# A change to a kernel

A Trainium2 kernel in raw Bass. Each change is traced through the code before it is run; then its result is given, and at the end why.

## The inputs

From the reference program:

~~~python
kernel_name = 'mk_adaln_ffn_d2_seqx_r8_8e9ffb'
~~~

The reference program's inputs, by name, type and shape:

~~~text
x: float32 [128, 32, 128]
cond_8: float32 [128, 8]
L0_cond_W_base: float32 [128, 128]
L0_cond_b_base: float32 [128]
L0_cond_As: float32 [8, 16, 128]
L0_cond_Bs: float32 [8, 128, 16]
L0_ffn_kernel: bfloat16 [128, 128]
L0_ffn_input_scale: float32 [1]
L0_ffn_kernel_scale: float32 [1]
L0_ffn_bias: bfloat16 [128]
L1_cond_weight: float32 [8, 128, 128]
L1_cond_mask: float32 [128, 128]
L1_cond_bias: float32 [128]
L1_ffn_ln1_g: float32 [128]
L1_ffn_ln1_b: float32 [128]
L1_ffn_ln2_g: float32 [128]
L1_ffn_ln2_b: float32 [128]
L1_ffn_wq: float32 [128, 128]
L1_ffn_bq: float32 [128]
L1_ffn_wk: float32 [128, 128]
L1_ffn_bk: float32 [128]
L1_ffn_wv: float32 [128, 128]
L1_ffn_bv: float32 [128]
L1_ffn_wo: float32 [128, 128]
L1_ffn_bo: float32 [128]
L1_ffn_gate_w: float32 [128, 8]
L1_ffn_gate_b: float32 [8]
L1_ffn_w1: float32 [8, 128, 512]
L1_ffn_b1: float32 [8, 512]
L1_ffn_w2: float32 [8, 512, 128]
L1_ffn_b2: float32 [8, 128]
~~~

## The kernel

This version passes the check below. Parts that the changes do not touch are left out, as marked.

~~~python
from contextlib import ExitStack
import numpy as np
import concourse.bass as bass
from concourse import mybir
F32 = mybir.dt.float32
BF16 = mybir.dt.bfloat16
U32 = mybir.dt.uint32
ALU = mybir.AluOpType
ACT = mybir.ActivationFunctionType
AX = mybir.AxisListType
P = 128
B, S, H = 128, 32, 128
N_TOK = B * S
# ... lines 14 to 17 left out
E, F = 8, 512
EPS = 1e-5
CHUNK = 512
NC = N_TOK // CHUNK
CB = CHUNK // S
NG = CHUNK // P
GB = P // S
HQ = 4
NI = H // 32
FB = F // P
# ... lines 28 to 39 stand in the diff
    [("lora_a", H), ("w_base", H), ("lora_b", H), ("lora_w", B), ("b_base", 1), ("s_in", 1), ("s_k", 1)],
    [("mask_o", 16), ("y_rep", B), ("mix_w", G * H), ("mix_mask", G * H)],
# ... lines 42 to 48 stand in the diff
def build(nc, x_t, packs, w1, kernel8, bias8, out):
    ctx = ExitStack()
    with ctx:
        def sb(name, shape, dt=F32):
            return ctx.enter_context(nc.sbuf_tensor(name, shape, dt))
        names = """in0 in1 in2 in3 in8 consts mix_masked setup setup2 bias8_out bias_mm x_in0 x_in1
            h_mm hs u_mm u_out uv uvs pow2 guard gv q8 y_mm y_out yb2 x1 ybd wb_mm wb_out
# ... lines 56 to 63 stand in the diff
                return
            eng.wait_ge(sem[name], value)
        def wait_turn(eng, name, s, u, turns):
            wait(eng, f"{name}{u}", (16 // turns) * (s - u) + 16)
# ... lines 68 to 70 left out
        col = {}
# ... lines 72 to 89 left out
        upper_b = sb("upper_b", [P, P], BF16)
        pad = sb("pad", [P, ROW])
        base = sb("base", [P, 2, E])
# ... lines 93 to 119 left out
        hn_t = sb("hn_t", [P, CHUNK])
# ... lines 121 to 132 left out
        o_t = sb("o_t", [P, NG, GB, S])
# ... lines 134 to 138 left out
        hn2_t = sb("hn2_t", [P, CHUNK])
        lg = sb("lg", [P, NG, E])
        lmax = sb("lmax", [P, NG])
        oh = sb("oh", [P, NG, E])
        oh_b = sb("oh_b", [P, NG, E], BF16)
        pos = sb("pos", [P, NG, E])
        slot_f = sb("slot_f", [P, NG])
# ... lines 146 to 158 stand in the diff
        mid = [sb(f"mid{n}", [P, FB, P]) for n in range(2)]
        res = [sb(f"res{n}", [P, H]) for n in range(4)]
        ob = [sb(f"ob{n}", [P, H]) for n in range(4)]
        id_u = [sb(f"id_u{n}", [P, 1], U32) for n in range(4)]
        so = ctx.enter_context(nc.psum_tensor("so", [P, 4, 512], F32))
        dn = [ctx.enter_context(nc.psum_tensor(f"d{n}", [P, 512], F32)) for n in range(4)]
        routed = nc.dram_tensor("routed", [(E + 1) * REGION, ROW], F32).ap()
        def groups(ap):
# ... lines 167 to 172 stand in the diff
            done = sem["setup"]
# ... lines 174 to 202 left out
        def setup2_dve(dve):
            done = sem["setup2"]
            dve.wait_ge(sem["in2"], 16)
            dve.tensor_scalar(bv_b[:, :], ones_b[:, :], col["bv"], None, ALU.mult).then_inc(done, 1)
            dve.tensor_scalar(bk_mask[:, :], col["mask_h"], col["bk"], None, ALU.mult).then_inc(done, 1)
            dve.tensor_copy(upper_b[:, :], col["upper"]).then_inc(done, 1)
# ... lines 209 to 371 stand in the diff
                wait(pool, "fin", s - 3)
                wait(pool, f"stored{u}", 4 * (s - u))
# ... lines 374 to 391 stand in the diff
            if between:
                between(eng)
# ... lines 394 to 403 left out
        def _(sp):
# ... lines 405 to 407 left out
            def iteration(a, n, j, m, p):
                if a is not None:
                    wait(sp, "x1", a - 1)
                    sp.dma_start(xb[:, p, :], x_t[:, bass.ds(a * CHUNK, CHUNK)]).then_inc(sem[f"x_in{p}"], 16)
# ... lines 412 to 422 stand in the diff
                    mm = pe.matmul(dn[MIX_BANK[k]][:, u * 256:(u + 1) * 256], col["mix_w"][:, blk * P:(blk + 1) * P],
                                   ybd[:, :, :].rearrange("p o b -> p (o b)"), start=True, stop=True)
                mm.then_inc(sem["wb_mm"], 1)
# ... lines 426 to 444 left out
            def iteration(a, n, j, m, p):
# ... lines 446 to 457 left out
                if m is not None:
# ... lines 459 to 464 stand in the diff
                    mm.then_inc(sem["wo_mm"], 1)
                if j is not None:
                    wait(pe, "o_t", j)
                    wait(pe, "q_out", j + 1)
# ... lines 469 to 474 stand in the diff
                    if m is not None:
                        wait(pe, "o_t", m + 1)
# ... lines 477 to 491 left out
                if m is not None:
                    wait(pe, "hn2", NG * (m + 1))
                    wait(pe, "xp", m + 1)
                    for g in range(NG):
                        mm = pe.transpose(dn[3][:, g * P:(g + 1) * P], rows[:, g, 0:H], col["ident"])
# ... lines 497 to 502 stand in the diff
                    wait(pe, "wb_out", 4 * a + 1)
                    mix(a, 2)
                    if m is not None:
                        wait(pe, "hn2_t", m + 1)
                    elif n is not None:
                        wait(pe, "v_out", n)
# ... lines 509 to 529 stand in the diff
                    wait(pe, "y_out", a if a is not None else NC)
                    for g in range(NG):
                        mm = pe.transpose(dn[2][:, g * P:(g + 1) * P], hn[:, g * P:(g + 1) * P], col["ident"])
# ... lines 533 to 535 left out
                if n is not None:
# ... lines 537 to 540 left out
                    for g in range(NG):
                        mm = pe.transpose(dn[3][:, g * P:(g + 1) * P], x1[:, q, g * P:(g + 1) * P], col["ident"])
                    mm.then_inc(sem["x1_tr"], 1)
                    wait(pe, "hn_t", n + 1)
# ... lines 545 to 557 stand in the diff
                    if m is not None:
                        wait(pe, "slot", 5 * m + 2)
                    pe.matmul(dn[0][:, :], col["wq"], hn_t[:, :], start=True, stop=True).then_inc(sem["qkv_mm"], 1)
# ... lines 561 to 570 left out
                if n is not None:
                    wait(pe, "x1_tok", n + 1)
                    for g in range(NG):
                        mm = pe.matmul(dn[3][:, g * P:(g + 1) * P], hn_t[:, g * P:(g + 1) * P], col["wv"],
                                       start=True, stop=True)
                    mm.then_inc(sem["qkv_mm"], 1)
# ... lines 577 to 591 stand in the diff
                    act.activation(pr[:, i, :], pr[:, i, :], ACT.Exp, scale=float(D) ** -0.5).then_inc(sem["sexp"], 1)
# ... lines 593 to 598 left out
            def iteration(a, n, j, m, p):
                q = 1 - p
                if a is not None:
# ... lines 602 to 607 left out
                    wait(act, "gv", a)
# ... lines 609 to 614 stand in the diff
                    for g in range(NG):
                        act.activation(rows[:, g, 0:H], xp[:, g * P:(g + 1) * P], ACT.Identity,
                                       bias=nmr2[:, g:g + 1], scale=rs2[:, 1, g:g + 1]).then_inc(sem["hn2"], 1)
                if j is not None:
                    exponentials(j, range(1, 2))
                if a is not None:
# ... lines 621 to 626 stand in the diff
                    act.activation(hn2_t[:, :], dn[3][:, :], ACT.Identity, bias=col["ln2_b"],
# ... lines 628 to 633 stand in the diff
                    wait(act, "nmr1", n + 1)
# ... lines 635 to 662 left out
                if a is not None:
                    wait(act, "y_mm", a + 1)
                    wait(act, "yb2", a)
                    act.activation(yb[:, :], dn[2][:, :], ACT.Copy, scale=s_out[:, 0:1]).then_inc(sem["y_out"], 1)
                if j is not None:
                    wait(act, "pv_mm", j + 1)
# ... lines 669 to 674 stand in the diff
                    act.activation(v[:, :, :], groups(dn[3][:, :]), ACT.Copy).then_inc(sem["v_out"], 1)
            def between(act):
                act.wait_ge(sem["setup2"], 5)
            act.wait_ge(sem["in8"], 32)
# ... lines 679 to 688 stand in the diff
                wait(dve, signal, 2 * NG * count + NG)
                hold(dve, "held_dve")
                for g in range(NG):
# ... lines 692 to 698 stand in the diff
                wait(dve, "pick", 6 * m + 2)
                dve.tensor_tensor(oh[:, :, :], lg[:, :, :], lmax[:, :].unsqueeze(2).to_broadcast([P, NG, E]),
# ... lines 701 to 707 left out
                dve.tensor_tensor(oh_b[:, :, :], lg[:, :, :], lmax[:, :].unsqueeze(2).to_broadcast([P, NG, E]),
                                  ALU.is_equal).then_inc(sem["pick"], 1)
# ... lines 710 to 718 stand in the diff
                wait(dve, "slot", 5 * m + 3)
                dve.tensor_reduce(slot_f[:, :], pos[:, :, :], AX.X, ALU.add).then_inc(sem["slot"], 1)
                wait(dve, "slot", 5 * m + 4)
                wait(dve, "scattered", 16 * NG * m)
                dve.tensor_copy(slot[:, :], slot_f[:, :]).then_inc(sem["slot"], 1)
# ... lines 724 to 743 left out
            def iteration(a, n, j, m, p):
# ... lines 745 to 755 left out
                if m is not None:
                    other_head(m, 3)
                    wait(dve, "diag", 3 * (m + 1))
                    wait(dve, "rt_mm", m + 1)
# ... lines 760 to 766 stand in the diff
                    wait(dve, "resid", m)
                    wait(dve, "hn2", NG * m)
                    dve.tensor_tensor(xp[:, :], dn[3][:, :], zb[:, q, :], ALU.add).then_inc(sem["xp"], 1)
                    wait(dve, "xp", m + 1)
# ... lines 771 to 780 stand in the diff
# ... lines 781 to 798 left out
# ... lines 799 to 806 stand in the diff
# ... lines 807 to 819 left out
                if a is not None:
                    wait(dve, "q8", 2 * a + 1)
                    wait(dve, "y_mm", a)
                    dve.scalar_tensor_tensor(q8[:, :], magic[:, :], 1.5 * 2.0 ** -6, gv[:, :], ALU.max,
# ... lines 824 to 829 stand in the diff
                    wait(dve, "y_out", a + 1)
                    wait(dve, "x1", a)
                    dve.tensor_scalar(yb2[:, :], yb[:, :], bias8f[:, 0:1], None, ALU.add).then_inc(sem["yb2"], 1)
                if j is not None:
# ... lines 834 to 841 stand in the diff
            pool.memset(pad[:, 0:2 * H], 0.0).then_inc(sem["consts"], 1)
            pool.memset(pad[:, 2 * H:ROW], PAD_ID).then_inc(sem["consts"], 1)
            pool.memset(ybd[:, :, :], 0.0).then_inc(sem["consts"], 1)
# ... lines 845 to 851 stand in the diff
                pool.tensor_scalar(dst[:, 0, :], mean_var[:, :, 1], EPS, 1.0, ALU.add, ALU.mult).then_inc(sem[signal], 1)
                wait(pool, signal, 2 * count + 1)
                pool.tensor_tensor(dst[:, 1, :], dst[:, 0, :], minus_half[:, :], ALU.pow).then_inc(sem[signal], 1)
            def iteration(a, n, j, m, p):
# ... lines 856 to 873 left out
                                       ALU.add).then_inc(sem["resid"], 1)
# ... lines 875 to 896 left out
                if n is not None:
                    wait(pool, "z", n + 1)
                    wait(pool, "xp", n - 1)
# ... lines 900 to 905 stand in the diff
                    wait(pool, "slot", 5 * (m + 1))
# ... lines 907 to 910 left out
                                                rows[:, g, :], None).then_inc(sem["scattered"], 16)
                if a is not None:
                    wait(pool, "yb2", a + 1)
# ... lines 914 to 920 stand in the diff
        "ident": np.eye(P),
        "mask_o": (p[:, None] // G == np.arange(16)),
        "mask_h": (p[:, None] % 32 // D == np.arange(HQ)),
        "upper": (p[:, None] < p[None, :]),
        "ids": p[:, None] + P * np.arange(N_TOK // P),
        "region": np.broadcast_to(REGION * np.arange(E), (P, E)),
# ... lines 927 to 933 stand in the diff
# ... lines 934 to 977 left out
~~~

## The check

Each version is built for the chip and then run in the instruction-level simulator with its race detector on. The run must end, and the outputs must be finite and agree with the reference within bounds. A version can fail by a data race, a semaphore race, a deadlock, NaN or inf, wrong values, a read of memory that it has not written, or a refusal by the build. The simulator fills memory that was never written with NaN and refuses most reads of bytes that still belong to an earlier tile.

## Change 1, to the kernel above

~~~diff
--- before.py
+++ after.py
@@ -28,12 +28,17 @@
 ROW = 2 * H + 1
 REGION = N_TOK + P
 NT = (N_TOK + E * (P - 1)) // P
-NF = -(-NT // 4)
+SNAP = 6
+NT1 = SNAP * (CHUNK // P) - (E - 1)
+NT2 = NT - NT1
+NF1, NF2 = -(-NT1 // 4), -(-NT2 // 4)
+NEARLY = 2
 PAD_ID = 65536.0
 FP8_MAX_IN = 464.0
 F32_MAX = 3.4028234e38
 MIX_BANK = (1, 2, 1, 3)
-SCHED_STEPS = 20
+FIRST_STEPS, FIRST_PAIR = 20, 15
+SECOND_STEPS, SECOND_PAIR = 20, 15
 SETUP_STEPS = 13
 W1_WIDTH = F + FB + H
 PACK = [
@@ -42,7 +47,7 @@
     [("ident", P), ("wq", H), ("wk", H), ("wv", H), ("wo", H), ("gate_w", E), ("ln1_g", 1), ("ln1_b", 1),
      ("ln2_g", 1), ("ln2_b", 1), ("bq", 1), ("bk", 1), ("mask_h", HQ), ("mix_bias", H), ("bv", 1), ("bo", H),
      ("gate_b", E), ("upper", P), ("ids", N_TOK // P), ("region", E), ("rank8", E), ("tile_no", 1),
-     ("tile_at", 1), ("expert_no", E), ("octal", 4 * NF)],
+     ("tile_at", 1), ("expert_no", E), ("octal", 4 * NF2)],
     [("w2", E * F)],
 ]
 WIDTH = [sum(w for _, w in part) for part in PACK]
@@ -56,8 +61,8 @@
             z_mm x1_tr x1_tok z ln1 rstd1 nmr1 hn hn_tr hn_t qkv_mm q_out kx_out v_out zb
             s_mm smax ssub sexp st sums rsum recip rcx pv_mm rt_mm diag0 diag o_t
             wo_mm xp ln2 rstd2 nmr2 hn2 resid tr2 hn2_t gate_mm pick rank_mm ids slot scattered
-            sched pads rows_in0 rows_in1 rows_in2 rows_in3 w1_in0 w1_in1 w1_in2 w1_in3 t_tr t_xt mid_mm relu_a relu_v out_mm
-            tiles_tr res fin stored0 stored1 stored2 stored3 held_pe held_dve held_pool""".split()
+            sched1 sched2 pads rows_in0 rows_in1 rows_in2 rows_in3 w1_in0 w1_in1 w1_in2 w1_in3 t_tr t_xt mid_mm relu_a relu_v out_mm
+            tiles_tr1 tiles_tr2 res fin stored0 stored1 stored2 stored3 held_pe held_dve held_pool""".split()
         sem = {n: ctx.enter_context(nc.semaphore(n)) for n in names}
         def wait(eng, name, value):
             if isinstance(value, int) and value <= 0:
@@ -146,13 +151,15 @@
         slot = sb("slot", [P, NG], U32)
         sched = {n: sb(f"sched_{n}", shape) for n, shape in dict(
             n=[P, E], c0=[P, 2 * E], c1=[P, 2 * E], c2=[P, 2 * E], c3=[P, 2 * E], off=[P, E], le=[P, E],
-            none=[P, 1], of=[P, 2, E], pair=[P, 2], octal=[1, 4 * NF], fours=[1, NF + 1],
-            eights=[1, NF]).items()}
+            none=[P, 1], of=[P, 2, E], pair=[P, 2], octal=[1, 4 * NF2], fours=[1, NF2 + 1], fours1=[1, NF1 + 1],
+            eights=[1, NF2], taken=[P, E + 1], took=[P, E], region2=[P, E]).items()}
         sched["in"] = sb("sched_in", [P, E])
         count_u = sb("count_u", [P, E], U32)
         pad_row = sb("pad_row", [1, E], U32)
-        rows_u = sb("rows_u", [1, NT], U32)
-        eights_u = sb("eights_u", [1, NF], U32)
+        rows1_u = sb("rows1_u", [1, NT1], U32)
+        rows2_u = sb("rows2_u", [1, NT2], U32)
+        eights1_u = sb("eights1_u", [1, NF1], U32)
+        eights2_u = sb("eights2_u", [1, NF2], U32)
         rin = [sb(f"rin{n}", [P, ROW]) for n in range(4)]
         xt = [sb(f"xt{n}", [P, P]) for n in range(2)]
         w1s = [sb(f"w1s{n}", [P, W1_WIDTH]) for n in range(4)]
@@ -167,6 +174,10 @@
             return ap.rearrange("p (g n) -> p g n", g=NG)
         def over_groups(ap):
             return ap.unsqueeze(1).to_broadcast([P, NG, ap.shape[1]])
+        def gates(m):
+            return dn[3] if isinstance(m, int) and m >= NC - 2 else dn[0]
+        def turned_back(j):
+            return dn[3] if isinstance(j, int) and j == NC - 1 else dn[1]
         def heads_out(h):
             return so[:, :, :].rearrange("p b (g h s) -> p (b g) h s", g=NG, h=HQ)[:, :, h, :]
         def setup_dve(dve):
@@ -209,163 +220,214 @@
             dve.tensor_copy(base[:, 0, :], col["region"]).then_inc(done, 1)
             dve.wait_ge(sem["bias_mm"], 1)
             dve.tensor_tensor(bo2[:, :], dn[3][:, 0:H], col["bo"], ALU.add).then_inc(done, 1)
-        def tiles(step):
-            for t in range(NT):
-                step(t, t % 4)
         def expert_words(eng):
             words = {}
-            def expert(t):
-                n = t // 8
-                if n not in words:
-                    words[n] = eng.value_load(eights_u[0:1, 2 * n:2 * n + 1], min_val=0, max_val=2 ** 24 - 1)
-                return (words[n] >> (3 * (t % 8))) & 7
+            def expert(s):
+                table, n, k = (eights1_u, s // 8, s % 8) if s < NT1 else (eights2_u, (s - NT1) // 8, (s - NT1) % 8)
+                if (s < NT1, n) not in words:
+                    words[s < NT1, n] = eng.value_load(table[0:1, 2 * n:2 * n + 1], min_val=0, max_val=2 ** 24 - 1)
+                return (words[s < NT1, n] >> (3 * k)) & 7
             return expert
-        def last(s, ahead):
-            return s + ahead >= NT
+        def side(s):
+            return 0 if s < NEARLY else (s - NEARLY + 1) % 2
+        def before(s):
+            return s - 1 if s <= NEARLY - 1 else s - 2 if s > NEARLY else -1
+        def bank_mid(s, k):
+            n = 0 if k < 3 else 2
+            return dn[n][:, (k % 3) * P:(k % 3 + 1) * P] if side(s) == 0 else so[:, n, (k % 3) * P:(k % 3 + 1) * P]
+        def bank_turn(s):
+            return dn[1][:, 0:P] if side(s) == 0 else so[:, 1, 0:P]
+        def bank_out(s):
+            n = 2 if s < NT1 else 3
+            return dn[n][:, P:P + H] if side(s) == 0 else so[:, n, P:P + H]
+        def ends(s):
+            return s in (NT1 - 1, NT - 1)
         def pad_rows(eng, experts):
-            eng.wait_ge(sem["consts"], 9)
-            eng.wait_ge(sem["sched"], 1)
+            eng.wait_ge(sem["consts"], 10)
+            eng.wait_ge(sem["sched2"], 1)
             for e in experts:
                 row = eng.value_load(pad_row[0:1, e:e + 1], min_val=0, max_val=E * REGION)
                 eng.dma_start(routed[bass.ds(row, P), :], pad[:, :]).then_inc(sem["pads"], 16)
         def moe_sp(sp):
-            pad_rows(sp, range(0, E // 2))
-            sp.wait_ge(sem["sched"], SCHED_STEPS - 4)
-            sp.wait_ge(sem["pads"], 16 * (E + 1))
-            sp.wait_ge(sem["scattered"], 16 * NG * NC)
             expert = expert_words(sp)
-            def step(s, u):
-                row = sp.value_load(rows_u[0:1, s:s + 1], min_val=0, max_val=E * REGION)
+            def load(s):
+                u = s % 4
+                table, n = (rows1_u, s) if s < NT1 else (rows2_u, s - NT1)
+                row = sp.value_load(table[0:1, n:n + 1], min_val=0, max_val=E * REGION)
                 wait(sp, "res", 2 * (s - 3))
                 sp.dma_start(rin[u][:, :], routed[bass.ds(row, P), :]).then_inc(sem[f"rows_in{u}"], 16)
                 wait(sp, "mid_mm", s - 3)
                 wait(sp, "relu_a", 3 * (s - 3))
                 wait(sp, "relu_v", s - 3)
                 sp.dma_start(w1s[u][:, :], w1[bass.ds(expert(s) * P, P), :]).then_inc(sem[f"w1_in{u}"], 16)
-            sp.wait_ge(sem["sched"], SCHED_STEPS)
-            tiles(step)
+            sp.wait_ge(sem["sched1"], FIRST_STEPS)
+            sp.wait_ge(sem["scattered"], 16 * NG * SNAP)
+            for s in range(NT1):
+                load(s)
+            pad_rows(sp, range(0, E // 2))
+            sp.wait_ge(sem["sched2"], SECOND_STEPS)
+            sp.wait_ge(sem["pads"], 16 * (E + 1))
+            sp.wait_ge(sem["scattered"], 16 * NG * NC)
+            for s in range(NT1, NT):
+                load(s)
         def moe_pe(pe):
-            def turn(s, u):
-                wait_turn(pe, "rows_in", s, u, 4)
-                wait(pe, "t_xt", s - 1)
-                pe.transpose(dn[u % 2][:, 0:P], rin[u][:, 0:H], col["ident"]).then_inc(sem["t_tr"], 1)
-            def hidden(s, u):
+            expert = expert_words(pe)
+            def turn(s):
+                wait_turn(pe, "rows_in", s, s % 4, 4)
+                if s == 0:
+                    wait(pe, "o_t", NC - 1)
+                if s == NEARLY:
+                    wait(pe, "o_t", NC)
+                wait(pe, "t_xt", before(s) + 1)
+                pe.transpose(bank_turn(s), rin[s % 4][:, 0:H], col["ident"]).then_inc(sem["t_tr"], 1)
+            def hidden(s):
+                wait_turn(pe, "w1_in", s, s % 4, 4)
+                if s == 0:
+                    wait(pe, "slot", 5 * (NC - 2))
+                    wait(pe, "q_out", NC)
+                    wait(pe, "sched1", FIRST_STEPS)
+                if s == NEARLY:
+                    wait(pe, "o_t", NC)
                 wait(pe, "t_xt", s + 1)
-                wait_turn(pe, "w1_in", s, u, 4)
-                wait(pe, "relu_a", 3 * (s - 1))
-                wait(pe, "relu_v", s - 1)
+                wait(pe, "relu_a", 3 * (before(s) + 1))
                 for k in range(FB):
-                    mm = pe.matmul(so[:, 2 * (k // 3) + u % 2, (k % 3) * P:(k % 3 + 1) * P],
-                                   w1s[u][:, k * P:(k + 1) * P], xt[u % 2][:, :], start=True, stop=True)
+                    if k == 3:
+                        wait(pe, "relu_v", before(s) + 1)
+                        wait(pe, "fin", before(s) + 1 if s < NT1 else NT1)
+                    mm = pe.matmul(bank_mid(s, k), w1s[s % 4][:, k * P:(k + 1) * P], xt[s % 2][:, :], start=True, stop=True)
                 mm.then_inc(sem["mid_mm"], 1)
-            def output(s, u, e):
+            def output(s):
+                e = expert(s)
                 wait(pe, "relu_a", 3 * (s + 1))
                 wait(pe, "relu_v", s + 1)
-                wait(pe, "fin", s - 1)
+                wait(pe, "fin", before(s) + 1)
+                if s == NT1:
+                    wait(pe, "slot", 5 * NC)
+                    wait(pe, "sched2", SECOND_STEPS)
                 for k in range(FB):
-                    mm = pe.matmul(dn[2 + u % 2][:, 0:H], mid[u % 2][:, k, :],
-                                   col["w2"][:, bass.ds(e * F + k * H, H)], start=(k == 0), stop=(k == FB - 1))
+                    mm = pe.matmul(bank_out(s), mid[s % 2][:, k, :], col["w2"][:, bass.ds(e * F + k * H, H)],
+                                   start=(k == 0), stop=(k == FB - 1))
                 mm.then_inc(sem["out_mm"], 1)
-            expert = expert_words(pe)
-            def step(s, u):
-                e = expert(s)
-                if not last(s, 1):
-                    hidden(s + 1, (u + 1) % 4)
-                if not last(s, 2):
-                    turn(s + 2, (u + 2) % 4)
-                output(s, u, e)
-            pe.wait_ge(sem["slot"], 5 * NC)
-            pe.wait_ge(sem["resid"], NC)
-            pe.wait_ge(sem["o_t"], NC)
-            pe.wait_ge(sem["hn2_t"], NC)
-            pe.wait_ge(sem["sched"], SCHED_STEPS - 5)
+            def step(s):
+                if not ends(s):
+                    hidden(s + 1)
+                    if not ends(s + 1):
+                        turn(s + 2)
+                output(s)
+            return turn, hidden, output, step
+        def pairs_pe(pe, bank, name):
             for k in range(2):
-                mm = pe.transpose(dn[0][0:1, k * P:(k + 1) * P], sched["pair"][:, k:k + 1], col["ident"])
-            mm.then_inc(sem["tiles_tr"], 1)
-            pe.wait_ge(sem["sched"], SCHED_STEPS)
-            pe.wait_ge(sem["in3"], 16)
-            turn(0, 0)
-            hidden(0, 0)
-            turn(1, 1)
-            tiles(step)
+                mm = pe.transpose(bank[0:1, k * P:(k + 1) * P], sched["pair"][:, k:k + 1], col["ident"])
+            mm.then_inc(sem[name], 1)
         def moe_act(act):
-            def normed(s, u):
+            def normed(s):
                 wait(act, "t_tr", s + 1)
                 wait(act, "mid_mm", s - 1)
-                act.activation(xt[u % 2][:, :], dn[u % 2][:, 0:P], ACT.Identity, bias=col["ln2_b"],
+                act.activation(xt[s % 2][:, :], bank_turn(s), ACT.Identity, bias=col["ln2_b"],
                                scale=col["ln2_g"]).then_inc(sem["t_xt"], 1)
-            def relu(s, u):
+            def relu(s):
                 wait(act, "mid_mm", s + 1)
                 wait(act, "out_mm", s - 1)
                 for k in range(3):
-                    act.activation(mid[u % 2][:, k, :], so[:, u % 2, k * P:(k + 1) * P], ACT.Relu,
-                                   bias=w1s[u][:, F + k:F + k + 1]).then_inc(sem["relu_a"], 1)
-            def step(s, u):
-                if not last(s, 2):
-                    normed(s + 2, (u + 2) % 4)
-                if not last(s, 1):
-                    relu(s + 1, (u + 1) % 4)
-            pad_rows(act, range(E // 2, E))
-            normed(0, 0)
-            normed(1, 1)
-            relu(0, 0)
-            tiles(step)
-        def moe_dve(dve):
-            count = [0]
-            def link(ins, ends=True):
-                count[0] += 1
-                ins.then_inc(sem["sched"], 1)
-                if ends:
-                    dve.wait_ge(sem["sched"], count[0])
+                    act.activation(mid[s % 2][:, k, :], bank_mid(s, k), ACT.Relu,
+                                   bias=w1s[s % 4][:, F + k:F + k + 1]).then_inc(sem["relu_a"], 1)
+            def step(s):
+                if not ends(s):
+                    if not ends(s + 1):
+                        normed(s + 2)
+                    relu(s + 1)
+            return normed, relu, step
+        def tables_dve(dve):
             t = sched
             tile_no, tile_at = col["tile_no"], col["tile_at"]
-            before, after = t["c3"][:, E - 1:2 * E - 1], t["c3"][:, E:2 * E]
-            dve.wait_ge(sem["slot"], 5 * NC)
-            dve.wait_ge(sem["consts"], 9)
-            link(dve.tensor_copy(pad_row[:, :], base[0:1, 0, :]), False)
-            link(dve.tensor_tensor(t["n"][:, :], base[:, 0, :], col["region"], ALU.subtract))
-            link(dve.tensor_scalar(count_u[:, :], t["n"][:, :], 1.0 / P, (P - 1) / P - 0.5 + 0.5 / P, ALU.mult, ALU.add))
-            link(dve.tensor_copy(t["c0"][:, E:2 * E], count_u[:, :]))
-            for n in range(3):
-                a, b = t[f"c{n}"], t[f"c{n + 1}"]
-                link(dve.tensor_tensor(b[:, E:2 * E], a[:, E:2 * E], a[:, E - 2 ** n:2 * E - 2 ** n], ALU.add))
-            link(dve.scalar_tensor_tensor(t["off"][:, :], before, -float(P), col["region"], ALU.mult, ALU.add), False)
-            link(dve.tensor_scalar(t["none"][:, :], after[:, E - 1:E], tile_no, float(E * REGION), ALU.is_le,
-                                   ALU.mult), False)
-            link(dve.tensor_scalar(t["le"][:, :], before, tile_no, None, ALU.is_le))
-            link(dve.scalar_tensor_tensor(t["in"][:, :], after, tile_no, t["le"][:, :], ALU.is_gt, ALU.mult))
-            link(dve.scalar_tensor_tensor(t["of"][:, 0, :], t["off"][:, :], tile_at, t["in"][:, :], ALU.add,
-                                          ALU.mult), False)
-            link(dve.tensor_tensor(t["of"][:, 1, :], t["in"][:, :], col["expert_no"], ALU.mult))
-            link(dve.tensor_reduce(t["pair"][:, :], t["of"][:, :, :], AX.X, ALU.add))
-            link(dve.tensor_tensor(t["pair"][:, 0:1], t["pair"][:, 0:1], t["none"][:, :], ALU.add))
-            dve.wait_ge(sem["tiles_tr"], 1)
-            link(dve.tensor_copy(rows_u[:, :], dn[0][0:1, 0:NT]), False)
-            link(dve.tensor_tensor(t["octal"][:, :], dn[0][0:1, P:P + 4 * NF], col["octal"][0:1, :], ALU.mult))
-            link(dve.tensor_reduce(t["fours"][:, 0:NF], t["octal"][:, :].rearrange("p (i k) -> p i k", k=4), AX.X,
-                                   ALU.add))
-            link(dve.scalar_tensor_tensor(t["eights"][:, :], t["fours"][:, 1:NF + 1], 8.0 ** 4,
-                                          t["fours"][:, 0:NF], ALU.mult, ALU.add))
-            link(dve.tensor_copy(eights_u[:, :], t["eights"][:, :]))
-            assert count[0] == SCHED_STEPS
-            def relu(s, u):
+            front, back = t["c3"][:, E - 1:2 * E - 1], t["c3"][:, E:2 * E]
+            def linker(name):
+                count = [0]
+                def link(ins, ends=True):
+                    count[0] += 1
+                    ins.then_inc(sem[name], 1)
+                    if ends:
+                        dve.wait_ge(sem[name], count[0])
+                return link, count
+            def running(link):
+                for n in range(3):
+                    a, b = t[f"c{n}"], t[f"c{n + 1}"]
+                    link(dve.tensor_tensor(b[:, E:2 * E], a[:, E:2 * E], a[:, E - 2 ** n:2 * E - 2 ** n], ALU.add))
+            def located(link, region):
+                link(dve.scalar_tensor_tensor(t["off"][:, :], front, -float(P), region, ALU.mult, ALU.add), False)
+                link(dve.tensor_scalar(t["le"][:, :], front, tile_no, None, ALU.is_le))
+                link(dve.scalar_tensor_tensor(t["in"][:, :], back, tile_no, t["le"][:, :], ALU.is_gt, ALU.mult))
+                link(dve.scalar_tensor_tensor(t["of"][:, 0, :], t["off"][:, :], tile_at, t["in"][:, :], ALU.add,
+                                              ALU.mult), False)
+                link(dve.tensor_tensor(t["of"][:, 1, :], t["in"][:, :], col["expert_no"], ALU.mult))
+                link(dve.tensor_reduce(t["pair"][:, :], t["of"][:, :, :], AX.X, ALU.add))
+            def packed(link, bank, rows_u, eights_u, fours, nt, nf):
+                link(dve.tensor_copy(rows_u[:, :], bank[0:1, 0:nt]), False)
+                link(dve.tensor_tensor(t["octal"][:, 0:4 * nf], bank[0:1, P:P + 4 * nf], col["octal"][0:1, 0:4 * nf],
+                                       ALU.mult))
+                link(dve.tensor_reduce(fours[:, 0:nf], t["octal"][:, 0:4 * nf].rearrange("p (i k) -> p i k", k=4),
+                                       AX.X, ALU.add))
+                link(dve.scalar_tensor_tensor(t["eights"][:, 0:nf], fours[:, 1:nf + 1], 8.0 ** 4, fours[:, 0:nf],
+                                              ALU.mult, ALU.add))
+                link(dve.tensor_copy(eights_u[:, :], t["eights"][:, 0:nf]))
+            link1, count1 = linker("sched1")
+            link2, count2 = linker("sched2")
+            def first_a():
+                dve.wait_ge(sem["consts"], 10)
+                wait(dve, "slot", 5 * SNAP)
+                link1(dve.tensor_tensor(t["n"][:, :], base[:, 0, :], col["region"], ALU.subtract))
+                link1(dve.tensor_scalar(count_u[:, :], t["n"][:, :], 1.0 / P, 1.0 / P + 0.5 - 0.5 / P, ALU.mult,
+                                        ALU.add))
+                link1(dve.tensor_scalar(t["c0"][:, E:2 * E], count_u[:, :], -1.0, None, ALU.add))
+                running(link1)
+                located(link1, col["region"])
+                link1(dve.tensor_scalar(t["taken"][:, :], t["c3"][:, E - 1:2 * E], float(NT1), None, ALU.min))
+                link1(dve.tensor_tensor(t["took"][:, :], t["taken"][:, 1:E + 1], t["taken"][:, 0:E], ALU.subtract))
+                link1(dve.scalar_tensor_tensor(t["region2"][:, :], t["took"][:, :], float(P), col["region"], ALU.mult,
+                                               ALU.add))
+                assert count1[0] == FIRST_PAIR, count1
+            def first_b():
+                wait(dve, "tiles_tr1", 1)
+                packed(link1, dn[2], rows1_u, eights1_u, t["fours1"], NT1, NF1)
+                assert count1[0] == FIRST_STEPS, count1
+            def second_a():
+                wait(dve, "slot", 5 * NC)
+                link2(dve.tensor_copy(pad_row[:, :], base[0:1, 0, :]), False)
+                link2(dve.tensor_tensor(t["n"][:, :], base[:, 0, :], t["region2"][:, :], ALU.subtract))
+                link2(dve.tensor_scalar(count_u[:, :], t["n"][:, :], 1.0 / P, (P - 1) / P - 0.5 + 0.5 / P, ALU.mult,
+                                        ALU.add))
+                link2(dve.tensor_copy(t["c0"][:, E:2 * E], count_u[:, :]))
+                running(link2)
+                link2(dve.tensor_scalar(t["none"][:, :], back[:, E - 1:E], tile_no, float(E * REGION), ALU.is_le,
+                                        ALU.mult), False)
+                located(link2, t["region2"][:, :])
+                link2(dve.tensor_tensor(t["pair"][:, 0:1], t["pair"][:, 0:1], t["none"][:, :], ALU.add))
+                assert count2[0] == SECOND_PAIR, count2
+            def second_b():
+                wait(dve, "tiles_tr2", 1)
+                packed(link2, dn[3], rows2_u, eights2_u, t["fours"], NT2, NF2)
+                assert count2[0] == SECOND_STEPS, count2
+            return first_a, first_b, second_a, second_b
+        def moe_dve(dve):
+            def relu(s):
                 wait(dve, "mid_mm", s + 1)
                 wait(dve, "out_mm", s - 1)
-                dve.tensor_scalar(mid[u % 2][:, 3, :], so[:, 2 + u % 2, 0:P], w1s[u][:, F + 3:F + 4], 0.0,
+                dve.tensor_scalar(mid[s % 2][:, 3, :], bank_mid(s, 3), w1s[s % 4][:, F + 3:F + 4], 0.0,
                                   ALU.add, ALU.max).then_inc(sem["relu_v"], 1)
-            def finish(s, u):
+            def finish(s):
+                u = s % 4
                 wait(dve, f"stored{u}", 4 * (s - u))
                 wait(dve, "res", 2 * s + 1)
                 wait(dve, "out_mm", s + 1)
-                dve.tensor_tensor(ob[u][:, :], dn[2 + u % 2][:, 0:H], res[u][:, :], ALU.add).then_inc(sem["fin"], 1)
-            def step(s, u):
-                if not last(s, 1):
-                    relu(s + 1, (u + 1) % 4)
-                finish(s, u)
-            relu(0, 0)
-            tiles(step)
+                dve.tensor_tensor(ob[u][:, :], bank_out(s), res[u][:, :], ALU.add).then_inc(sem["fin"], 1)
+            def step(s):
+                if not ends(s):
+                    relu(s + 1)
+                finish(s)
+            return relu, finish, step
         def moe_pool(pool):
-            def residual(s, u):
+            def residual(s):
+                u = s % 4
                 wait_turn(pool, "rows_in", s, u, 4)
                 wait(pool, "t_tr", s + 1)
                 wait_turn(pool, "w1_in", s, u, 4)
@@ -374,18 +436,18 @@
                 hold(pool, "held_pool")
                 pool.tensor_tensor(res[u][:, :], rin[u][:, H:2 * H], w1s[u][:, F + FB:], ALU.add).then_inc(sem["res"], 1)
                 pool.tensor_copy(id_u[u][:, :], rin[u][:, 2 * H:ROW]).then_inc(sem["res"], 1)
-            def step(s, u):
-                if not last(s, 1):
-                    residual(s + 1, (u + 1) % 4)
+            def store(s):
+                u = s % 4
                 wait(pool, "res", 2 * (s + 1))
                 wait(pool, "fin", s + 1)
                 hold(pool, "held_pool")
                 pool.indirect_dma_start(out, bass.IndirectOffsetOnAxis(id_u[u][:, 0:1], 0), ob[u][:, :], None,
                                         bounds_check=N_TOK - 1, oob_is_err=False).then_inc(sem[f"stored{u}"], 16)
-            residual(0, 0)
-            tiles(step)
-            for u in range(4):
-                pool.wait_ge(sem[f"stored{u}"], 16 * ((NT - u + 3) // 4))
+            def step(s):
+                if not ends(s):
+                    residual(s + 1)
+                store(s)
+            return residual, store, step
         block = ctx.enter_context(nc.Block())
         def run(eng, iteration, between=None):
             iteration(0, None, None, None, 0)
@@ -412,11 +474,14 @@
                 if isinstance(a, int) and a < 3:
                     sp.dma_start(pk[a + 1][:, :], packs[a + 1]).then_inc(sem[f"in{a + 1}"], 16)
             run(sp, iteration)
-            sp.wait_ge(sem["consts"], 9)
+            sp.wait_ge(sem["consts"], 10)
             sp.dma_start(routed[E * REGION:E * REGION + P, :], pad[:, :]).then_inc(sem["pads"], 16)
             moe_sp(sp)
         @block.tensor
         def _(pe):
+            turn, hidden, output, step = moe_pe(pe)
+            def late(m):
+                return isinstance(m, int) and m >= NC - 2
             def mix(a, k):
                 for u in range(2):
                     blk = 2 * k + u
@@ -459,6 +524,8 @@
                     wait(pe, "o_t", m + 1)
                     wait(pe, "v_out", m + 2 if not isinstance(m, int) else min(m + 2, NC))
                     wait(pe, "hn2_t", m)
+                    if isinstance(m, int) and m == NC - 1:
+                        wait(pe, "slot", 5 * m)
                     for g in range(NG):
                         mm = pe.matmul(dn[3][:, g * P:(g + 1) * P], o_t[:, g, :, :].rearrange("p b s -> p (b s)"),
                                        col["wo"], start=True, stop=True)
@@ -469,6 +536,18 @@
                     wait(pe, "kx_out", HQ * (j + 1))
                     hold(pe, "held_pe")
                     scores(range(0, 2))
+                if late(m) and m == NC - 2:
+                    wait(pe, "hn_t", NC)
+                    wait(pe, "y_out", NC)
+                    wait(pe, "sched1", FIRST_PAIR)
+                    pairs_pe(pe, dn[2], "tiles_tr1")
+                if late(m) and m == NC - 1:
+                    turn(2)
+                    output(1)
+                    hidden(2)
+                    turn(3)
+                    step(2)
+                    step(3)
                 if a is not None:
                     wait(pe, "ybd", a + 1)
                     wait(pe, "wb_out", 4 * a)
@@ -497,6 +576,8 @@
                     mm.then_inc(sem["tr2"], 1)
                 if j is not None:
                     scores(range(3, NI))
+                if late(m) and m == NC - 2:
+                    turn(0)
                 if a is not None:
                     wait(pe, "u_out", a + 1)
                     mix(a, 1)
@@ -509,21 +590,27 @@
                     else:
                         pe.wait_ge(sem["setup2"], 5)
                     mix(a, 3)
+                if late(m) and m == NC - 1:
+                    step(4)
                 if m is not None:
                     wait(pe, "hn2_t", m + 1)
                     if n is not None:
                         wait(pe, "z", n + 1)
                     else:
-                        wait(pe, "q_out", NC)
                         wait(pe, "slot", 5 * m)
                     for g in range(NG):
-                        mm = pe.matmul(dn[0][:, g * E:(g + 1) * E], hn2_t[:, g * P:(g + 1) * P], col["gate_w"],
+                        mm = pe.matmul(gates(m)[:, g * E:(g + 1) * E], hn2_t[:, g * P:(g + 1) * P], col["gate_w"],
                                        start=True, stop=True)
                     mm.then_inc(sem["gate_mm"], 1)
                 if j is not None:
+                    if late(m) and m == NC - 2:
+                        hidden(0)
+                        turn(1)
                     wait(pe, "st", NI * (j + 1))
                     hold(pe, "held_pe")
                     values(range(0, 1))
+                if late(m) and m == NC - 1:
+                    step(5)
                 if n is not None:
                     wait(pe, "hn", NG * (n + 1))
                     wait(pe, "wb_out", 4 * a + 2 if a is not None else 4 * NC)
@@ -545,13 +632,16 @@
                     pe.matmul(dn[1][:, :], col["wk"], hn_t[:, :], start=True, stop=True).then_inc(sem["qkv_mm"], 1)
                 if m is not None:
                     wait(pe, "pick", 6 * (m + 1))
-                    pe.matmul(dn[0][:, 64:64 + NG * E], upper_b[:, :], oh_b[:, :, :].rearrange("p g e -> p (g e)"),
+                    pe.matmul(gates(m)[:, 64:64 + NG * E], upper_b[:, :], oh_b[:, :, :].rearrange("p g e -> p (g e)"),
                               start=True, stop=False, skip_group_check=True)
                     for g in range(NG):
-                        mm = pe.matmul(dn[0][:, 64 + (g + 1) * E:64 + (NG + 1) * E].rearrange("p (g e) -> p g e", e=E),
+                        mm = pe.matmul(gates(m)[:, 64 + (g + 1) * E:64 + (NG + 1) * E].rearrange("p (g e) -> p g e", e=E),
                                        ones_b[:, :], oh_b[:, g, :].unsqueeze(1).to_broadcast([P, NG - g, E]),
                                        start=False, stop=(g == NG - 1), skip_group_check=True)
                     mm.then_inc(sem["rank_mm"], 1)
+                if late(m) and m == NC - 2:
+                    pe.wait_ge(sem["in3"], 16)
+                    output(0)
                 if j is not None:
                     values(range(2, 3))
                 if n is not None:
@@ -577,15 +667,30 @@
                 if j is not None:
                     wait(pe, "rcx", j + 1)
                     wait(pe, "kx_out", HQ * (n + 1) if n is not None else HQ * NC)
-                    for g in range(NG):
-                        mm = pe.transpose(dn[1][:, g * P:(g + 1) * P],
+                    if isinstance(j, int) and j == NC - 1:
+                        wait(pe, "slot", 5 * (NC - 1))
+                    for g in range(NG):
+                        mm = pe.transpose(turned_back(j)[:, g * P:(g + 1) * P],
                                           rc[:, g * NH:(g + 1) * NH, :].rearrange("p h d -> p (h d)"), col["ident"])
                     mm.then_inc(sem["rt_mm"], 1)
+                if late(m) and m == NC - 2:
+                    hidden(1)
             pe.wait_ge(sem["in0"], 16)
             run(pe, iteration)
-            moe_pe(pe)
+            for s in range(6, 10):
+                step(s)
+            wait(pe, "sched2", SECOND_PAIR)
+            pairs_pe(pe, dn[3], "tiles_tr2")
+            for s in range(10, NT1):
+                step(s)
+            turn(NT1)
+            hidden(NT1)
+            turn(NT1 + 1)
+            for s in range(NT1, NT):
+                step(s)
         @block.scalar
         def _(act):
+            normed, relu, step = moe_act(act)
             def exponentials(j, blocks):
                 for i in blocks:
                     wait(act, "ssub", NI * j + i + 1)
@@ -609,6 +714,12 @@
                     act.activation(uvs[:, :], ub[:, :], ACT.Copy, scale=r_in20[:, 0:1]).then_inc(sem["uvs"], 1)
                 if j is not None:
                     exponentials(j, range(0, 1))
+                last = isinstance(m, int) and m == NC - 1
+                if last:
+                    normed(2)
+                    relu(2)
+                    normed(3)
+                    step(2)
                 if m is not None:
                     wait(act, "nmr2", m + 1)
                     wait(act, "scattered", 16 * NG * m)
@@ -621,6 +732,8 @@
                     mix_out(a, 0)
                 if j is not None:
                     exponentials(j, range(2, 3))
+                if last:
+                    step(3)
                 if m is not None:
                     wait(act, "tr2", m + 1)
                     wait(act, "gate_mm", m)
@@ -628,6 +741,10 @@
                                    scale=col["ln2_g"]).then_inc(sem["hn2_t"], 1)
                 if j is not None:
                     exponentials(j, range(3, NI))
+                if isinstance(m, int) and m == NC - 2:
+                    normed(0)
+                    relu(0)
+                    normed(1)
                 if a is not None:
                     mix_out(a, 1)
                 if n is not None:
@@ -669,6 +786,8 @@
                     wait(act, "o_t", j)
                     act.activation(acc[:, :, :], heads_out(0), ACT.Copy,
                                    scale=col["mask_h"][:, 0:1]).then_inc(sem["diag0"], 1)
+                if isinstance(m, int) and m == NC - 2:
+                    relu(1)
                 if n is not None:
                     wait(act, "qkv_mm", 3 * n + 3)
                     wait(act, "pv_mm", n)
@@ -679,10 +798,21 @@
             act.activation(bias8f[:, :], bias8_in[:, :], ACT.Copy).then_inc(sem["bias8_out"], 1)
             act.wait_ge(sem["setup"], 6)
             run(act, iteration, between)
-            moe_act(act)
+            for s in range(4, 9):
+                step(s)
+            pad_rows(act, range(E // 2, E))
+            for s in range(9, NT1):
+                step(s)
+            normed(NT1)
+            normed(NT1 + 1)
+            relu(NT1)
+            for s in range(NT1, NT):
+                step(s)
         @block.vector
         def _(dve):
             setup_dve(dve)
+            first_a, first_b, second_a, second_b = tables_dve(dve)
+            relu, finish, step = moe_dve(dve)
             def norm(stats, mean_var, src, signal, count):
                 for g in range(NG):
                     dve.bn_stats(stats[:, g, :], src(g)).then_inc(sem[signal], 1)
@@ -692,7 +822,7 @@
                     dve.bn_aggr(mean_var[:, g, :], stats[:, g, :]).then_inc(sem[signal], 1)
             def pick(m):
                 wait(dve, "gate_mm", m + 1)
-                dve.tensor_tensor(lg[:, :, :], dn[0][:, 0:NG * E].rearrange("p (g e) -> p g e", e=E),
+                dve.tensor_tensor(lg[:, :, :], gates(m)[:, 0:NG * E].rearrange("p (g e) -> p g e", e=E),
                                   over_groups(col["gate_b"]), ALU.add).then_inc(sem["pick"], 1)
                 wait(dve, "pick", 6 * m + 1)
                 dve.tensor_reduce(lmax[:, :], lg[:, :, :], AX.X, ALU.max).then_inc(sem["pick"], 1)
@@ -710,9 +840,9 @@
             def place(m, p):
                 q = 1 - p
                 wait(dve, "rank_mm", m + 1)
-                dve.tensor_tensor(pos[:, :, :], dn[0][:, 64:64 + NG * E].rearrange("p (g e) -> p g e", e=E),
+                dve.tensor_tensor(pos[:, :, :], gates(m)[:, 64:64 + NG * E].rearrange("p (g e) -> p g e", e=E),
                                   over_groups(base[:, q, :]), ALU.add).then_inc(sem["slot"], 1)
-                dve.tensor_tensor(base[:, p, :], dn[0][:, 64 + NG * E:64 + (NG + 1) * E], base[:, q, :],
+                dve.tensor_tensor(base[:, p, :], gates(m)[:, 64 + NG * E:64 + (NG + 1) * E], base[:, q, :],
                                   ALU.add).then_inc(sem["slot"], 1)
                 wait(dve, "slot", 5 * m + 2)
                 dve.tensor_tensor(pos[:, :, :], pos[:, :, :], oh_b[:, :, :], ALU.mult).then_inc(sem["slot"], 1)
@@ -760,7 +890,7 @@
                     wait(dve, "wo_mm", m)
                     dve.tensor_tensor(o_t[:, :, :, :].rearrange("p g b s -> p b g s"),
                                       acc[:, :, :].rearrange("p (b g) s -> p b g s", b=GB),
-                                      dn[1][:, :].rearrange("p (g b s) -> p b g s", g=NG, b=GB),
+                                      turned_back(m)[:, :].rearrange("p (g b s) -> p b g s", g=NG, b=GB),
                                       ALU.mult).then_inc(sem["o_t"], 1)
                     wait(dve, "wo_mm", m + 1)
                     wait(dve, "zb", m + 1)
@@ -771,10 +901,19 @@
                     norm(bn2, mv2, lambda g: xp[:, g * P:(g + 1) * P], "ln2", m)
                 if j is not None:
                     shifted(j, range(0, 1))
+                early, last = (isinstance(m, int) and m == k for k in (NC - 2, NC - 1))
+                if last:
+                    finish(1)
+                    relu(2)
                 if m is not None:
                     wait(dve, "rstd2", 2 * (m + 1))
                     dve.scalar_tensor_tensor(nmr2[:, :], mv2[:, :, 0], -1.0, rs2[:, 1, :], ALU.mult,
                                              ALU.mult).then_inc(sem["nmr2"], 1)
+                if early:
+                    first_b()
+                if last:
+                    step(2)
+                    step(3)
                 if j is not None:
                     shifted(j, range(1, 2))
                 if n is not None:
@@ -799,8 +938,14 @@
                 if j is not None:
                     turned(j, 2)
                     turned(j, 3)
+                if last:
+                    step(4)
                 if m is not None:
                     pick(m)
+                if early:
+                    relu(0)
+                if last:
+                    step(5)
                 if a is not None:
                     wait(dve, "uv", a + 1)
                     dve.tensor_scalar(magic[:, :].bitcast(U32), uv[:, :].bitcast(U32), 0x7F800000, 0x00400000,
@@ -824,6 +969,8 @@
                                              ALU.subtract).then_inc(sem["q8"], 1)
                 if m is not None:
                     place(m, p)
+                if early:
+                    finish(0)
                 if a is not None:
                     if isinstance(a, int) and a == 0:
                         dve.wait_ge(sem["bias8_out"], 1)
@@ -834,8 +981,22 @@
                     wait(dve, "diag0", j + 1)
                     other_head(j, 1)
                     other_head(j, 2)
+                if isinstance(m, int) and m == SNAP - 1:
+                    first_a()
+                if early:
+                    relu(1)
             run(dve, iteration)
-            moe_dve(dve)
+            for s in range(6, 9):
+                step(s)
+            second_a()
+            for s in range(9, 12):
+                step(s)
+            second_b()
+            for s in range(12, NT1):
+                step(s)
+            relu(NT1)
+            for s in range(NT1, NT):
+                step(s)
         @block.gpsimd
         def _(pool):
             pool.memset(minus_half[:, :], -0.5).then_inc(sem["consts"], 1)
@@ -845,7 +1006,9 @@
             for n in range(4):
                 pool.memset(sched[f"c{n}"][:, :], 0.0).then_inc(sem["consts"], 1)
             pool.memset(sched["fours"][:, :], 0.0).then_inc(sem["consts"], 1)
-            pool.wait_ge(sem["consts"], 9)
+            pool.memset(sched["fours1"][:, :], 0.0).then_inc(sem["consts"], 1)
+            pool.wait_ge(sem["consts"], 10)
+            residual, store, step = moe_pool(pool)
             def rstd(dst, mean_var, signal, source, count):
                 wait(pool, source, 2 * NG * (count + 1))
                 hold(pool, "held_pool")
@@ -900,6 +1063,19 @@
                     pool.wait_ge(sem["setup2"], 5)
                     pool.tensor_tensor(groups(zb[:, q, :]), groups(z[:, :]), over_groups(bo2[:, :]),
                                        ALU.add).then_inc(sem["zb"], 1)
+                early, last = (isinstance(m, int) and m == k for k in (NC - 2, NC - 1))
+                if early:
+                    residual(0)
+                    residual(1)
+                if last:
+                    store(0)
+                    residual(2)
+                    store(1)
+                    residual(3)
+                    store(2)
+                    step(3)
+                    step(4)
+                    step(5)
                 if m is not None:
                     wait(pool, "ids", m + 1)
                     wait(pool, "resid", m + 1)
@@ -914,7 +1090,13 @@
                     wait(pool, "x1_tr", a - 1)
                     pool.tensor_tensor(x1[:, p, :], xb[:, p, :], yb2[:, :], ALU.add).then_inc(sem["x1"], 1)
             run(pool, iteration)
-            moe_pool(pool)
+            for s in range(6, NT1):
+                step(s)
+            residual(NT1)
+            for s in range(NT1, NT):
+                step(s)
+            for u in range(4):
+                pool.wait_ge(sem[f"stored{u}"], 16 * ((NT - u + 3) // 4))
 def shape_constants():
     p = np.arange(P)
     c = {
@@ -927,7 +1109,7 @@
         "rank8": np.broadcast_to(E - np.arange(E), (P, E)),
         "tile_no": p[:, None],
         "tile_at": P * p[:, None],
-        "octal": np.broadcast_to(8 ** (np.arange(4 * NF) % 4), (P, 4 * NF)),
+        "octal": np.broadcast_to(8 ** (np.arange(4 * NF2) % 4), (P, 4 * NF2)),
         "expert_no": np.broadcast_to(np.arange(E), (P, E)),
     }
     return {k: np.ascontiguousarray(x, np.float32) for k, x in c.items()}
~~~

### Trace

1. Hunks in order.
   - Constants: `SNAP`, `NT1`, `NT2`, `NF1`, `NF2` and step counts. `octal` narrows.
   - Semaphores: `sched` becomes `sched1`/`sched2`, `tiles_tr` becomes `tiles_tr1`/`tiles_tr2`.
   - SBUF: `rows1_u`, `rows2_u`, `eights1_u`, `eights2_u`, `fours1`, `taken`, `took`, `region2`.
   - Bank helpers: `gates`, `turned_back`, `side`, `before`, `bank_mid`, `bank_turn`, `bank_out`.
   - MoE functions return steps. SP loads 17 tiles, then pads, then 22 tiles.
   - PE, ACT, DVE and Pool place tiles 0 to 5 inside iterations m=6 and m=7, with the rest after `run`.
   - One more memset: `consts` goes 9 to 10.

2. Sizes. N_TOK=4096, NC=8, NG=4. NT=5112//128=39, NT1=24-7=17, NT2=22, NF1=5, NF2=6. After six chunks 3072 rows exist, and at most 8·127 lie in partial tiles, so at least 2056 rows are in full tiles, hence at least 17 tiles. The remainder is 1920 rows, (1920+1016)//128=22 tiles. Both tables suffice. Words: s=16 reads `eights1_u[4]` (width 5); the second table reads index 4 of 6. `fours1[5]` and `fours[6]` come from memsets, covered by `consts` 10 (minus_half, two pad, ybd, four c, two fours).

3. Step counts. First: 3 + 3 + 6 + 3 = 15, plus 5 = 20. Second: 4 + 3 + 1 + 6 + 1 = 15, plus 5 = 20. The asserts hold.

4. Is the floor right? `n/P + 1/P + 0.5 - 0.5/P` for n=qP+r is q + r/P + 0.5 + 0.5/P, between q+0.5+0.5/P and q+1.5-0.5/P. Under the rounding that the old ceiling formula needs, this gives q+1, and the next op adds -1. `taken` caps the running count at 17 (c3 columns 7 to 15, width 9), `took` is the difference, and `region2` moves each region's start past the taken tiles. Correct.

5. Which iterations carry integers? PE scores of j need q_out j+1 at the top and m needs o_t m+1, so m=a-3 and j=a-2. Then m=5 has n=7, j=6; m=6 has j=7; m=7 is alone; all three come after a=7. The body of `run` is left out, but this tail must be unrolled since a is None there. Parity: m=0 reads `base[:, 0]`, so m=5 and m=7 write it. `first_a` reads `base[:, 0]` after slot 30, and m=6 only writes `base[:, 1]`. The snapshot is right.

6. Does SP load rows still being scattered? It waits `scattered` 16·4·6=384. Chunk 6 cannot contribute early, because ACT waits for 384 before writing `rows`. Later scatters go past the full tiles that are read, so addresses are disjoint. Pads start at the final base, also disjoint from first-phase tiles; second loads wait for pads 144, scattered 512 and sched2 20.

7. Bank dn[2] for `pairs_pe`. Waits hn_t 8 and y_out 8 cover earlier readers. DVE reads it in `first_b`; `hidden(0)` writes `dn[2][:, 0:P]` only after `sched1` 20. Closed.

8. Banks dn[0] and dn[1]. `turn(0)` waits o_t 7, the last reader of dn[1], as j=7 turns back into dn[3]. `hidden(0)` waits slot 30 and q_out 8, the last gate and q reads of dn[0]. Gates of m=6 and 7 are in dn[3].

9. Bank dn[3] by hand. m=6: wo, xp, tr2, hn2_t 7, gate, pick 42, rank, place, then the j=7 transpose after slot 35. m=7: o_t 8 reads it, wo waits o_t 8, then tr2 waits xp 8, gate waits hn2_t 8, rank waits pick 48. The second pair transposes wait sched2 15, which follows slot 40. `output(17)` (side 0, dn[3]) waits sched2 20. No overlap of engines is left.

10. Sides: tiles 0,1 on side 0, 2 on side 1, 3 on side 0, and so on. `before(3)`=1, `before(2)`=-1. `hidden(1)` waits relu_a 3, relu_v 1, fin 1. `output(1)` waits fin 1. `hidden(3)` waits relu_a 6, relu_v 2, fin 2. so[...] is first written by `turn(2)` under o_t 8. At the seam, `hidden(17)` and `hidden(18)` wait fin 17, freeing dn[2] and so[2] of the earlier outputs; `output(19)` waits fin 18. The output group and the k=3 block share a bank, but `start=True` clears bits only after the earlier group has finished and been read.

11. Deadlock at m=6? PE: pairs, tr2, turn(0), gate, hidden(0), turn(1), values, rank, output(0), values, rt, hidden(1). ACT: hn2_t, exponentials, normed(0), relu(0), normed(1), later relu(1). DVE: first_b, softmax, pick, relu(0), place, finish(0), relu(1). Pool: residual(0), residual(1) (t_tr 2), scatter. finish(0) needs res 1 and out_mm 1; neither needs anything behind finish(0). hidden(1) needs fin 1, already ahead of DVE relu(1). The middle Pool lines for j are left out.

12. m=7. PE: turn(2), output(1), hidden(2), turn(3), step(2), step(3). ACT `step(2)` issues normed(4), needing t_tr 5 from PE step(2), whose hidden(3) needs t_xt 4 (already issued), relu_a 6, fin 2 (DVE finish(1)). DVE finish(1) needs out_mm 2. Then ACT reaches nmr2 8, issued by DVE before its step(2). PE step(4) hidden(5) needs normed(5) in ACT step(3) and fin 4 in DVE step(3). PE step(5) hidden(6) needs normed(6), which ACT issues after hn2_t 8; its tr2 precedes. DVE pick(7) waits gate_mm 8, which PE issues before step(5). Pool residual(6) needs t_tr 7 from PE step(4). All advance.

13. Tail. PE stops for sched2 15 after step(9). DVE step(8) needs hidden(9) and output(8), both earlier, then runs `second_a`. ACT's pads wait sched2 1 after its step(8). DVE `second_b` waits tiles_tr2, sent after PE step(9). At the seam ACT normed(18) needs turn(18), following hidden(17), which needs only t_xt 18 from normed(17).

14. `output(17)` calls `expert(s)` before its `sched2` wait. Is the table word unwritten? `turn(17)` already waited on rows_in1, and SP issued that load after sched2 20, so the read is ordered. `output(0)` follows hidden(0)'s `sched1` wait, and `in3` is waited before it for w2.

15. Slot reuse: `load(s)` waits res 2(s-3), mid_mm, relu_a 3(s-3), relu_v, so tile s-4 has finished with rin and w1s. Pool residual(4) waits stored0 16. New SBUF is a few hundred bytes. New DVE operands are fp32 or uint32 in legal places; Pool touches no PSUM.

16. Weighing: no fault was found. The riskiest new access is the dn[3] sharing between gates, rank and the last turn-back, closed by `wait(pe, "slot", 5 * (NC - 1))`; next is the early dn[2] use, closed by `wait(pe, "sched1", FIRST_STEPS)`. Residual doubt lies in the left-out Pool and DVE lines. The forecast is a pass.

Verdict before the run: it passes the check (chance of passing: 82 in 100).

### Result

The version passed the check. It also gave the right result on a Trainium2 chip.

## Why change 1 passed

A near version deadlocked:

~~~text
DeadlockException: Deadlock detected!
simulate(): machine quiescent with 14 timeline(s) still parked — deadlock:
  Core 0: PE waits for DVE, DVE waits for PE.
  The program has branches, so an instruction said to be still to come may never run.
  Core 0: PE is stuck at I-3180 (Matmult, kernel.py:297): fin (Sem194) is 7 and must be >= 8. DVE I-6531 (TensorTensor, kernel.py:421) would add 1, but comes 8 instructions after I-6516, where DVE is stuck; 31 more instructions would add to it.
[cut]
~~~

From that version to this one (the hunks that bear on the fault; 8 others are left out):

~~~diff
--- before.py
+++ after.py
@@ -391,5 +391,5 @@
                 packed(link1, dn[2], rows1_u, eights1_u, t["fours1"], NT1, NF1)
                 assert count1[0] == FIRST_STEPS, count1
-            def second():
+            def second_a():
                 wait(dve, "slot", 5 * NC)
                 link2(dve.tensor_copy(pad_row[:, :], base[0:1, 0, :]), False)
@@ -404,8 +404,9 @@
                 link2(dve.tensor_tensor(t["pair"][:, 0:1], t["pair"][:, 0:1], t["none"][:, :], ALU.add))
                 assert count2[0] == SECOND_PAIR, count2
+            def second_b():
                 wait(dve, "tiles_tr2", 1)
                 packed(link2, dn[3], rows2_u, eights2_u, t["fours"], NT2, NF2)
                 assert count2[0] == SECOND_STEPS, count2
-            return first_a, first_b, second
+            return first_a, first_b, second_a, second_b
         def moe_dve(dve):
             def relu(s):
@@ -675,8 +678,10 @@
             pe.wait_ge(sem["in0"], 16)
             run(pe, iteration)
-            for s in range(5, NT1):
+            for s in range(6, 10):
                 step(s)
             wait(pe, "sched2", SECOND_PAIR)
             pairs_pe(pe, dn[3], "tiles_tr2")
+            for s in range(10, NT1):
+                step(s)
             turn(NT1)
             hidden(NT1)
@@ -979,8 +987,11 @@
                     relu(1)
             run(dve, iteration)
-            step(5)
-            step(6)
-            second()
-            for s in range(7, NT1):
+            for s in range(6, 9):
+                step(s)
+            second_a()
+            for s in range(9, 12):
+                step(s)
+            second_b()
+            for s in range(12, NT1):
                 step(s)
             relu(NT1)
~~~

The easiest place to break is the handshake for the second table. DVE sits in `wait(dve, "tiles_tr2", 1)`, and only PE's `pairs_pe(pe, dn[3], "tiles_tr2")` releases it. PE must reach that call using only the `fin` values that DVE posts before stopping.

In the near version, DVE ran `step(5)`, `step(6)`, then the undivided `second()`, so `fin` stopped at 7. PE sent the pairs only after `for s in range(5, NT1)`, that is after tile 16. In PE's step(8), `hidden(9)` has `before(9)` = 7 and waits for fin 8. This matches "fin (Sem194) is 7 and must be >= 8". The increment is `finish(7)`, behind DVE's stop, and tiles 8 to 38 give the "31 more". That the stop I-6516 is the `tiles_tr2` wait is inferred from the code.

Here `for s in range(6, 10)` precedes the pairs. Their last `fin` need is 9 (`hidden(10)`), and DVE posts it in step(8), before `second_a()`. `second_a()` also gives the `sched2` 15 that PE waits for. DVE then runs steps 9 to 11 before `second_b()`. Step(9) needs `hidden(10)`, which precedes the pairs. Steps 10 and 11 need PE work after the pairs, which `second_a()` has already released. The rule comes from the code's in-order waits and the message.

The trace in hindsight. The forecast was right. Step 13 decided it, placing `second_a`, the pairs and `second_b` in order. It left out the deciding count: PE needs fin 9 before the pairs, and DVE has posted 9. Step 16 ranked `dn[3]` sharing as riskiest and did not name this cycle.

False: step 13, `hidden(17)` "needs only t_xt 18"; it also waits for its w1 load, relu_a 48, relu_v 16 and fin 17, all supplied ahead of it. Step 1, ACT placing "tiles 0 to 5" inside iterations; its last call there is `step(3)`, so `relu(5)` comes after `run`.

Step 5 inferred the unrolled tail from left-out lines of `run`, and step 11 leaves out Pool lines. The passing run settles these doubts for the simulator; the chip gave the right result.

To carry over. When a table build that waits on another engine is put inside a software pipeline, count the highest progress semaphore the other engine needs before its release, and compare it with what the waiting engine has posted before it stops.
